# A change to a kernel

A Trainium2 kernel in raw Bass. Each change is traced through the code before it is run; then its result is given, and at the end why.

## The kernel

This version passes the check below. Parts that the changes do not touch are left out, as marked.

~~~python
import numpy as np
import concourse.bass as bass
from concourse import mybir
F32 = mybir.dt.float32
F32R = mybir.dt.float32r
BF16 = mybir.dt.bfloat16
F16 = mybir.dt.float16
I32 = mybir.dt.int32
ALU = mybir.AluOpType
ACT = mybir.ActivationFunctionType
AX = mybir.AxisListType
P = 128
N = 384
NT = N // P
D = 1024
KT = D // P
HALF = 512
E = 12672
ET = E // P
HEADS, HD = 16, 64
EXPERTS, CAP, HID = 8, 120, 4096
# ... lines 22 to 33 stand in the diff
SQ = 4
# ... lines 35 to 49 left out
    at, ends = 0, {}
# ... lines 51 to 57 left out
class Tally:
    def __init__(self, stages):
        self.start, at = {}, 0
# ... lines 61 to 64 left out
    def after(self, name, n=None):
        return self.start[name + ".end"] if n is None else self.start[name] + n
# ... lines 67 to 74 stand in the diff
        at = (sbuf_at[0] + 31) // 32 * 32
        sbuf_at[0] = at + nbytes
        return at
    def place(name, at, shape, dt):
        return nc.alloc_sbuf_tensor_at(name, shape, dt, offset=at)
    def new(name, shape, dt):
        size = 2 if dt in (BF16, F16) else 4
        return place(name, region(int(np.prod(shape[1:])) * size), shape, dt)
# ... lines 83 to 85 left out
    XR = region(12288)
    x = place("x_res", XR, [P, NT, D], F32)
    att_mask = place("att_mask", XR, [P, NT, N], F32)
    wq_t = [place(f"wq_t{i}", XR + 4608 + 2048 * i, [P, HALF], F32) for i in range(3)]
    counts = new("counts", [P, NT, N], F32)
    ident = new("ident", [P, P], F32)
    ones = new("ones", [P, P], F32)
    before = new("before", [P, P], F32)
# ... lines 94 to 96 left out
    node_iota = new("node_iota", [P, N], F16)
# ... lines 98 to 108 left out
    src_f = new("src_f", [P, ET], F32)
# ... lines 110 to 130 left out
    sml = {n: new("sml_" + n, [P, NT, EXPERTS], F32)
           for n in ("logit", "t1", "t2", "oh1", "oh2", "rank", "keep", "prob")}
# ... lines 133 to 139 stand in the diff
    WF = region(32768)
    assert sbuf_at[0] <= nc.sbuf_usable_end, (sbuf_at[0], nc.sbuf_usable_end)
    xn = place("xn", F0, [P, NT, D], F32)
    pair_hi = [place(f"pair_hi{i}", PA[i], [P, KT, N], F32R) for i in range(3)]
    pair_lo = [place(f"pair_lo{i}", PB[i], [P, KT, N], F32R) for i in range(3)]
# ... lines 145 to 150 left out
    key_f = place("key_f", PA[2] + 2048, [P, ET], F32)
# ... lines 152 to 154 left out
    key_diag = [place(f"key_diag{i}", PA[2] + 4096 + 1536 * i, [P, N], F32) for i in range(3)]
# ... lines 156 to 166 left out
    att_s = [place(f"att_s{i}", PB[0] + 4608 * i, [P, NT, N], F32) for i in range(2)]
    att_t = [place(f"att_t{i}", PB[2] + 4608 * i, [P, NT, N], F32) for i in range(2)]
# ... lines 169 to 177 stand in the diff
    gnn = place("gnn", PA[2], [P, NT, HALF], F32)
    g_c = place("g_c", PB[2], [P, NT, N], F32)
# ... lines 180 to 191 left out
    y_sb = place("y_sb", PA[2] + 8192, [P, D], F32)
# ... lines 193 to 196 left out
    give_t = place("give_t", PB[0] + 8192, [P, N], F32)
    ct = place("ct", WF + 24576, [P, NT, N], F32)
    h2 = place("h2", PA[1], [P, NT, D], F32)
    mix_a = [place(f"mix_a{i}", PA[2] + 1536 * i, [P, N], F32) for i in range(2)]
    mix_b = [place(f"mix_b{i}", PA[2] + 3072 + 1536 * i, [P, N], F32) for i in range(2)]
    mix_hi = [pair_hi[0], pair_hi[1]]
# ... lines 203 to 209 left out
    ohr_src = [place(f"ohr_src{i}", PA[2] + 1536 * i, [P, N], F32R) for i in range(3)]
    ohr_hi = [place(f"ohr_hi{i}", PA[2] + 4608 + 1536 * i, [P, N], F32R) for i in range(3)]
    ohr_lo = [place(f"ohr_lo{i}", PB[2] + 1536 * i, [P, N], F32R) for i in range(3)]
    ew_hi = new("ew_hi", [P, ET], F32R)
# ... lines 214 to 220 stand in the diff
    bank = [nc.alloc_psum_tensor(f"bank{i}", [P, HALF], F32) for i in range(8)]
    S = {}
    def sem(name):
        if name not in S:
            S[name] = nc.alloc_semaphore(name)
        return S[name]
# ... lines 227 to 230 left out
    in_small, x_in, wf_in = sem("in_small"), sem("x_in"), sem("wf_in")
    act_evac, dve_evac = sem("act_evac"), sem("dve_evac")
    var_ready, std_ready, xn_ready = sem("var_ready"), sem("std_ready"), sem("xn_ready")
    pe_bank = sem("pe_bank")
# ... lines 235 to 243 stand in the diff
        n = u // 2
        act.wait_ge(raw_full[n % RAW], 16 * (n // RAW + 1) + it * (16 * per // 2 // RAW))
        if u >= SPL:
            act.wait_ge(unit_used, u - SPL + 1 + it * per)
        act.activation(w_hi[u % SPL][:], raw[n % RAW][:, u % 2, :], ACT.Copy).then_inc(hi_done, 1)
    def split_lo(dve, u, it=0, per=0):
# ... lines 250 to 256 left out
    def mm2(pe, o, lh, ll, r, start, stop):
        pe.matmul(o, lh, r, start=start, stop=False)
# ... lines 259 to 264 stand in the diff
        t_end = [MOE_END[("U", j + 1)] for j in range(HCH - 1)] + [MOE_END[("D", HCH - 3)]]
        def sem(self, n):
            return sem("moe_" + n)
# ... lines 268 to 278 left out
        name, chunks, units, blocks, end = "ffn3", 6, FFN3_UNITS, FFN3_BLOCKS, FFN3_END
        w, sw, per, gb, func = P, P // 2, 2, (0, 3), ACT.Silu
        t_end = [FFN3_END[("U", j + 1)] for j in range(5)] + [FFN3_END[("D", 3)]]
        def sem(self, n):
            return sem("f3_" + n)
# ... lines 284 to 301 left out
    moe, ffn3 = Moe(), Ffn3()
    moe.xe_hi, moe.xe_lo = xe_hi, xe_lo
    ffn3.xe_hi, ffn3.xe_lo = x3_hi, x3_lo
    @block.sync
    def _(sp):
        def load(n, dst, src, it=0, per=0, inc=16):
            if n >= RAW:
                sp.wait_ge(lo_done, 2 * (n - RAW) + 2 + it * 2 * per)
            sp.dma_start(dst, src).then_inc(raw_full[n % RAW], inc)
        def square(name, w):
            v = w.rearrange("(a k p) (h n) -> h a p k n", p=P, k=4, n=HALF)
            for i in range(SQ):
# ... lines 314 to 319 stand in the diff
        sp.dma_start(wf[:], a["wf"].rearrange("(t p) c -> p t c", p=P)).then_inc(wf_in, 16)
# ... lines 321 to 323 left out
        for i in range(2):
# ... lines 325 to 330 stand in the diff
        fc_v = a["c_fc"].rearrange("e (a k p) (h n) -> e h a p k n", p=P, k=4, n=HALF)
# ... lines 332 to 345 left out
        sp.dma_start(proj_b[:], a["pb"]).then_inc(sem("pb_in"), 16)
        sp.dma_start(down_b[:], a["bd"]).then_inc(sem("bd_in"), 16)
# ... lines 348 to 395 left out
    def _(pool):
        pool.memset(ident[:], 0.0).then_inc(sem("pool_set"), 1)
        pool.memset(ones[:], 1.0).then_inc(sem("pool_set"), 1)
        pool.memset(ones_bf[:], 1.0).then_inc(sem("pool_set"), 1)
        pool.memset(row_sel[:], 0.0).then_inc(sem("pool_set"), 1)
        pool.memset(zeros_bf[:], 0.0).then_inc(consts, 1)
        pool.wait_ge(sem("pool_set"), 4)
        pool.affine_select(out=ident[:], in_=ident[:], compare_op=ALU.not_equal, fill=1.0, base=0,
                           pattern=[[-1, P]], channel_multiplier=1).then_inc(consts, 1)
        pool.affine_select(out=before[:], in_=ones[:], compare_op=ALU.is_gt, fill=0.0, base=0,
                           pattern=[[1, P]], channel_multiplier=-1).then_inc(consts, 1)
        pool.affine_select(out=before_bf[:], in_=ones_bf[:], compare_op=ALU.is_gt, fill=0.0, base=0,
                           pattern=[[1, P]], channel_multiplier=-1).then_inc(consts, 1)
        pool.affine_select(out=row_sel[:], in_=row_sel[:], compare_op=ALU.not_equal, fill=1.0, base=0,
                           pattern=[[1, EXPERTS], [0, P]], channel_multiplier=-1).then_inc(consts, 1)
        kw = dict(allow_small_or_imprecise_dtypes=True)
        pool.iota(node_iota[:], [[1, N]], base=0, channel_multiplier=0, **kw).then_inc(consts, 1)
        pool.iota(slot_iota[:], [[1, P]], base=0, channel_multiplier=0, **kw).then_inc(consts, 1)
# ... lines 414 to 424 stand in the diff
            act.dma_start(dst, src).then_inc(sem(s), 16)
# ... lines 426 to 443 left out
        at = [0]
# ... lines 445 to 461 left out
        def t_stage(name, dst, bias):
            b = unit_of(name)
            for h in range(2):
                hi_upto(b + 4 * h + 8)
                act.wait_ge(unit_used, b + 4 * h + 4)
                for o in range(4 * h, 4 * h + 4):
                    act.activation(dst[:, o, :], bank[o][:, 0:N], ACT.Identity,
                                   bias=bias[:, o:o + 1]).then_inc(act_evac, 1)
# ... lines 470 to 513 left out
        for kt in range(HALF // P):
# ... lines 515 to 539 left out
        def expert_act(L, e, last=False):
# ... lines 541 to 565 left out
        at[0] = unit_of("w2") + SPL
        layer_std(4)
        transposed_in("t4", pair_hi[0])
# ... lines 569 to 575 stand in the diff
                           scale=one_minus[("mu_r", "mu_k")[m]][:, kt:kt + 1]).then_inc(sem("mix_a"), 1)
# ... lines 577 to 591 stand in the diff
            act.wait_ge(unit_used, b + 4 * h + 4)
# ... lines 593 to 618 left out
        act.activation(sml["t2"][:], sml["t1"][:], ACT.Exp).then_inc(sem("sm_exp"), 1)
# ... lines 620 to 624 left out
    def _(dve):
        links = [0]
        def link(ins):
            links[0] += 1
            ins.then_inc(sem("dve_link"), 1)
            dve.wait_ge(sem("dve_link"), links[0])
        at = [0]
        def lo_upto(u):
# ... lines 633 to 646 stand in the diff
                    ins = dve.bn_stats(stats[:, nt, 6 * h:6 * h + 6], x[:, nt, h * HALF:(h + 1) * HALF])
# ... lines 648 to 662 left out
        def t_stage(name, hi, lo, bias):
            b = unit_of(name)
            for h in range(2):
                lo_upto(b + 4 * h + 8)
                for o in range(4 * h, 4 * h + 4):
# ... lines 668 to 707 stand in the diff
        dve.wait_ge(sem("tw_neg"), 1)
# ... lines 709 to 711 left out
        dve.wait_ge(x_in, 16)
# ... lines 713 to 721 left out
# ... lines 722 to 735 stand in the diff
                    t = bass.ds(9 * it + (3 * b + c), 1)
# ... lines 737 to 739 left out
        dve.wait_ge(sem("key_cmp"), ET // 3 + 3)
# ... lines 741 to 781 left out
# ... lines 782 to 788 stand in the diff
        lo_upto(unit_of("wiv"))
        def n_stage(name, done, stage_at=None):
            b = unit_of(name)
            for h in range(2):
                lo_upto(b + 4 * h + 8)
                dve.wait_ge(unit_used, b + 4 * h + 4)
                for nt in range(NT):
                    done(nt, h, bank[4 * h + nt]).then_inc(dve_evac, 1)
        def add_bias(dst, row):
# ... lines 798 to 805 stand in the diff
# ... lines 806 to 817 left out
        for h in range(HEADS):
# ... lines 819 to 826 left out
# ... lines 827 to 832 stand in the diff
                cols = slice(h * HALF, (h + 1) * HALF)
# ... lines 834 to 837 left out
        dve.wait_ge(x_in, 32)
        n_stage("wo", add_x_bias(brow[1]))
# ... lines 840 to 847 stand in the diff
                dve.wait_ge(pe_bank, PE_BANK.after(name, kt + 1))
# ... lines 849 to 884 left out
        for nt in range(NT):
            dve.tensor_tensor(gnn[:, nt, :], bank[nt][:], brow[1][:, 0:HALF], ALU.add).then_inc(dve_evac, 1)
        dve.wait_ge(dve_evac, DVE_EVAC.after("w1"))
        for nt in range(NT):
# ... lines 889 to 920 left out
        for nt in range(NT):
# ... lines 922 to 932 left out
        def spread(c):
            return col[c][:].unsqueeze(2).broadcast_to([P, NT, EXPERTS])
# ... lines 935 to 937 left out
            link(dve.tensor_tensor(sml["t1"][:], src[:], spread(m), ALU.is_equal))
            link(dve.tensor_tensor(sml["t1"][:], sml["t1"][:], pick, ALU.mult))
            link(dve.tensor_reduce(col["nmax"][:], sml["t1"][:], AX.X, ALU.max))
            link(dve.tensor_tensor(oh[:], sml["t1"][:], spread("nmax"), ALU.is_equal))
# ... lines 942 to 944 left out
        link(dve.scalar_tensor_tensor(sml["t2"][:], sml["oh1"][:], -BIG, sml["logit"][:], ALU.mult, ALU.add))
# ... lines 946 to 956 left out
        ranks = bank[1][:, 0:NT * 16].rearrange("p (t e) -> p t e", t=NT)
# ... lines 958 to 960 left out
        link(dve.scalar_tensor_tensor(sml["t1"][:], ranks[:, :, 0:EXPERTS], 1.0, sml["keep"][:], ALU.add, ALU.mult))
        link(dve.tensor_tensor(sml["prob"][:], sml["keep"][:], spread("p1"), ALU.mult))
        link(dve.tensor_tensor(sml["rank"][:], ranks[:, :, EXPERTS:16],
                               tot_sb[:].unsqueeze(1).broadcast_to([P, NT, EXPERTS]), ALU.add))
        link(dve.scalar_tensor_tensor(sml["keep"][:], sml["rank"][:], float(CAP), sml["oh2"][:], ALU.is_lt, ALU.mult))
        link(dve.scalar_tensor_tensor(sml["t2"][:], sml["rank"][:], 1.0, sml["keep"][:], ALU.add, ALU.mult))
        by_expert = lambda t: t[:, 0:EXPERTS, :].rearrange("p e t -> p t e")
        dve.scalar_tensor_tensor(by_expert(rank_e), sml["t1"][:], -1.0, sml["t2"][:], ALU.add, ALU.add)
        link(dve.tensor_tensor(sml["keep"][:], sml["keep"][:], spread("p2"), ALU.mult))
# ... lines 970 to 976 stand in the diff
            if not first:
# ... lines 978 to 983 left out
        def make_give(L, e):
            for nt in range(NT):
                for k in range(L.per):
                    i = bass.ds(L.per * e + k, 1)
# ... lines 988 to 1002 stand in the diff
                dve.tensor_tensor(L.xe_lo[:, 4 * g:4 * g + 4, :],
# ... lines 1004 to 1012 stand in the diff
                cols = slice(h * HALF, (h + 1) * HALF)
# ... lines 1014 to 1016 left out
        def expert_dve(L, e, last=False):
            ub = unit_of(L.name)
            for v in range(L.units):
# ... lines 1020 to 1042 left out
                if v == L.units - 1:
                    dve.wait_ge(unit_used, (ub + v + 1) + L.units * e)
                    for k in range(L.per):
                        rows = slice(k * 64, k * 64 + 64) if L.per == 2 else slice(0, L.w)
                        for h in range(2):
                            dve.tensor_copy(y_sb[rows, h * HALF:(h + 1) * HALF], bank[4 + 2 * k + h][rows, :]) \
# ... lines 1049 to 1055 stand in the diff
        add_results(moe, EXPERTS)
        at[0] = unit_of("w2") + SPL
        dve.wait_ge(moe.sem("comb_dve"), 6 * EXPERTS + 6)
# ... lines 1059 to 1062 left out
        for h in range(2):
            for nt in range(NT):
                cols = slice(h * HALF, (h + 1) * HALF)
                dve.wait_ge(pe_bank, PE_BANK.after("agg2", NT * h + nt + 1))
                dve.scalar_tensor_tensor(x[:, nt, cols], bank[3 * h + nt][:], dis["out2"][:, nt:nt + 1],
                                         x[:, nt, cols], ALU.mult, ALU.add).then_inc(dve_evac, 1)
        dve.wait_ge(dve_evac, DVE_EVAC.after("agg2"))
        for n in ("mu_r", "mu_k"):
            dve.tensor_scalar(one_minus[n][:], bias_cols[n][:], -1.0, 1.0, ALU.mult, ALU.add)
# ... lines 1072 to 1080 stand in the diff
                dve.scalar_tensor_tensor(mix_b[i % 2][:], bank[kt][:, 0:N],
                                         bias_cols[("mu_r", "mu_k")[m]][:, kt:kt + 1], mix_a[i % 2][:],
                                         ALU.mult, ALU.add).then_inc(sem("mix_b"), 1)
                dve.wait_ge(sem("mix_hi"), i + 1)
                dve.tensor_tensor(pair_lo[m][:, kt, :], mix_b[i % 2][:], pair_hi[m][:, kt, :].bitcast(F32),
                                  ALU.subtract).then_inc(sem("mix_lo"), 1)
# ... lines 1087 to 1101 left out
        dve.wait_ge(dve_evac, DVE_EVAC.after("wvv"))
# ... lines 1103 to 1105 left out
        with dve.Fori(0, ET // 3) as it:
# ... lines 1107 to 1113 stand in the diff
                                  ALU.is_equal, ALU.mult).then_inc(sem("ohr_ready"), 1)
        dve.wait_ge(pe_bank, PE_BANK.after("wt"))
# ... lines 1116 to 1153 left out
        dve.tensor_tensor(sml["t1"][:], sml["logit"][:], spread("m1"), ALU.subtract).then_inc(sem("sm_in"), 1)
        dve.wait_ge(sem("sm_exp"), 1)
        link(dve.tensor_reduce(col["sum"][:], sml["t2"][:], AX.X, ALU.add))
        link(dve.reciprocal(col["rec"][:], col["sum"][:]))
# ... lines 1158 to 1191 stand in the diff
        expert_dve(ffn3, GROUPS - 1, last=True)
        add_results(ffn3, GROUPS)
    @block.tensor
# ... lines 1195 to 1212 stand in the diff
                            w = slice(kk * HALF + o * P, kk * HALF + (o + 1) * P)
                            kt = 2 * j + kk
# ... lines 1215 to 1227 stand in the diff
                        w = slice(kk * HALF, (kk + 1) * HALF)
                        for nt in range(NT):
                            n = slice(nt * P, (nt + 1) * P)
                            ins = mm3(pe, bank[4 * h + nt][:], xh[:, kt, n], xl[:, kt, n],
# ... lines 1232 to 1239 stand in the diff
                pe.wait_ge(sem("key_diag"), 3 * it + (b + 1))
                pe.wait_ge(sem("key_cmp"), 3 * it + (b + 1))
                pe.matmul(bank[b][:, 0:N], ones[:], key_diag[b][:], start=True, stop=True).then_inc(pe_bank, 1)
        pe.wait_ge(sem("key_cmp"), ET // 3 + 3)
# ... lines 1244 to 1306 left out
        for h in range(HEADS):
# ... lines 1308 to 1315 left out
            if h:
# ... lines 1317 to 1326 stand in the diff
            for j in range(i, KT):
# ... lines 1328 to 1331 left out
                if i != j:
# ... lines 1333 to 1341 stand in the diff
            for nt in range(NT):
                for kt in range(KT):
# ... lines 1344 to 1352 stand in the diff
                ins = pe.transpose(bank[4 + m][:, st * P:(st + 1) * P], counts[:, st, m * P:(m + 1) * P], ident[:])
            ins.then_inc(pe_bank, 1)
        pe.wait_ge(dve_evac, DVE_EVAC.after("t2"))
# ... lines 1356 to 1358 left out
        for kt in range(HALF // P):
# ... lines 1360 to 1364 left out
        for nt in range(NT):
# ... lines 1366 to 1391 left out
        def logits(name, w):
# ... lines 1393 to 1396 left out
            ins.then_inc(pe_bank, 1)
        def small_T(src, b):
            for nt in range(NT):
# ... lines 1400 to 1413 stand in the diff
        pe.wait_ge(sem("oh_ready2"), 2)
        for nt in range(NT):
# ... lines 1416 to 1420 left out
                            start=(t == 0), stop=(t == NT - 1))
# ... lines 1422 to 1430 stand in the diff
                for k in range(4):
# ... lines 1432 to 1442 left out
        def combine(L, e, ks=range(6)):
# ... lines 1444 to 1450 left out
        def expert_pe(L, e, last=False):
# ... lines 1452 to 1493 left out
            for kind, j in L.blocks:
# ... lines 1495 to 1508 left out
                else:
                    down(j)
# ... lines 1511 to 1526 stand in the diff
                for dt in range(NT):
# ... lines 1528 to 1538 stand in the diff
        pe.wait_ge(dve_evac, DVE_EVAC.after("wvv"))
        for m in range(NT):
            ins = zero(m, True)
        ins.then_inc(sem("ohr_used"), 3)
# ... lines 1543 to 1548 stand in the diff
                    ins = pe.matmul(bank[m][:, 0:N], s, ohr_lo[b][:], start=False, stop=False, skip_group_check=True)
                ins.then_inc(sem("ohr_used"), 1)
# ... lines 1551 to 1556 left out
        ins.then_inc(pe_bank, 1)
        pe.wait_ge(sem("wt_norm"), 3)
        for kt in range(KT):
            for st in range(NT):
# ... lines 1561 to 1586 stand in the diff
        expert_pe(ffn3, GROUPS - 1, last=True)
# ... lines 1588 to 1592 left out
    cols = lambda v: c(_np.asarray(v).reshape(-1, P).T)
# ... lines 1594 to 1634 left out
~~~

## The check

Each version is built for the chip and then run in the instruction-level simulator with its race detector on. The run must end, and the outputs must be finite and agree with the reference within bounds. A version can fail by a data race, a semaphore race, a deadlock, NaN or inf, wrong values, a read of memory that it has not written, or a refusal by the build. The simulator fills memory that was never written with NaN and refuses most reads of bytes that still belong to an earlier tile.

## Change 1, to the kernel above

~~~diff
--- before.py
+++ after.py
@@ -22,12 +22,15 @@
 SMALL_LOADS = 18
 HCH = HID // HALF
 GROUPS, SLOTS, F3 = 4, 48, 2730
+LIFT, TRIFLE = 2.0 ** 64, 2.0 ** -100
 CH3 = [456] * 5 + [450]
 OFF3 = [sum(CH3[:j]) for j in range(6)]
 ROUNDS = 4
+MIX = [(0, 0)] + [p for kt in range(1, KT) for p in ((kt, 0), (kt - 1, 1))] + [(KT - 1, 1)]
 EPS = 1e-5
 BIG = 1e30
 FP6_MAX, FP6_EPS = 7.5, 1e-30
+QCHUNKS = 2 * KT
 MAGIC = 1.5 * 2 ** 20
 EXP0 = 28
 GROUP_A = 51
@@ -67,8 +70,8 @@
 ACT_EVAC = Tally([("t0", 8), ("wq", 8), ("wk", 8), ("wiq", 8), ("wv", 8), ("wik", 8), ("to", 8), ("t1", 4),
                   ("t2", 8), ("t3", 4), ("t4", 8), ("wr", 6), ("wkk", 8), ("agg3", 8), ("t7", 4)])
 DVE_EVAC = Tally([("t0", 8), ("wq", 8), ("wk", 8), ("wv", 8), ("wiv", 6), ("to", 8), ("wo", 6), ("t1", 4),
-                  ("ffn", 6), ("t2", 8), ("w1", 3), ("t3", 4), ("pb", 6), ("t4", 8), ("w2", 6), ("agg2", 6),
-                  ("wkk", 8), ("wvv", 6), ("agg3", 8), ("w3", 6), ("t7", 4), ("bd", 6)])
+                  ("ffn", 6), ("t2", 8), ("w1", 3), ("t3", 4), ("t4", 8), ("w2", 6), ("agg2", 6),
+                  ("wkk", 8), ("wvv", 6), ("agg3", 8), ("w3", 6), ("t7", 4)])
 def program(nc, a, out):
     sbuf_at = [nc.sbuf_base]
     def region(nbytes):
@@ -133,7 +136,6 @@
     rank_e = new("rank_e", [P, EXPERTS + 2, NT], F32)
     prob_e = new("prob_e", [P, EXPERTS + 2, NT], F32)
     oh_bf = new("oh_bf", [P, NT, 2 * EXPERTS], BF16)
-    prob_t = new("prob_t", [EXPERTS, N], F32)
     F0 = region(12288)
     PA = [region(12288) for _ in range(3)]
     PB = [region(12288) for _ in range(3)]
@@ -169,9 +171,11 @@
     att_o = place("att_o", PA[1], [P, NT, D], F32)
     wf = place("wf", WF, [P, KT, D], F32)
     xdT = place("xdT", PA[1], [P, KT, N], F32)
+    wf_scale = new("wf_scale", [P, QCHUNKS * 16], F32)
     q_scale = new("q_scale", [P, D // 32], F32)
     q_rec = new("q_rec", [P, D // 32], F32)
-    xq_t = [place(f"xq_t{i}", PB[2] + 4096 * i, [P, D], F32) for i in range(3)]
+    xq_t = [place(f"xq_t{i}", PB[2] + 4096 * i, [P, D], F32) for i in range(2)]
+    xq_pool = [place(f"xq_pool{i}", PB[0] + 4096 * i, [P, D], F32) for i in range(2)]
     gnn_t = place("gnn_t", WF, [P, HALF // P, N], F32)
     proj_b = place("proj_b", WF + 16384, [EXPERTS, D], F32)
     down_b = place("down_b", WF + 20480, [EXPERTS, D], F32)
@@ -214,7 +218,7 @@
     ew_lo = new("ew_lo", [P, ET], F32)
     cmp_t = place("cmp_t", PA[2], [P, 2 * NT, N], F32)
     cmp_r = new("cmp_r", [P, 2, EXPERTS, NT], F32)
-    before3 = place("before3", PB[2], [P, NT, N], F32)
+    earlier3 = place("earlier3", PB[2], [P, NT, N], F32)
     s_t = place("s_t", PB[2] + 4608, [EXPERTS, N], F32)
     tot_sb = new("tot_sb", [P, EXPERTS], F32)
     assert sbuf_at[0] <= nc.sbuf_usable_end, (sbuf_at[0], nc.sbuf_usable_end)
@@ -235,9 +239,9 @@
     out_done = sem("out_done")
     PE_BANK = Tally([("t0", 8), ("edge_keys", ET // 3), ("codes_a", 1), ("codes_b", 1), ("to", 8),
                      ("wfT", 36), ("t1", 8), ("ffn", 6), ("t2", 8), ("ctT", 3), ("t3", 8),
-                     ("logits", 1), ("ranks", 1), ("probT", 1), ("pb", 6), ("t4", 8), ("agg2", 6), ("t5", 8),
+                     ("logits", 1), ("ranks", 1), ("probT", 1), ("t4", 8), ("agg2", 6), ("t5", 8),
                      ("wt", 1), ("win", 1), ("agg3", 8), ("t7", 8), ("logits3", 1), ("sT", 1), ("cmp", 8),
-                     ("gT", 1), ("bd", 6)])
+                     ("gT", 1)])
     def unit_of(name, n=0):
         return 2 * PIECE[name] + n
     def split_hi(act, u, it=0, per=0):
@@ -259,6 +263,50 @@
         return pe.matmul(o, ll, r, start=False, stop=stop)
     block_cm = nc.Block()
     block = block_cm.__enter__()
+    QFRONT, QSTEPS = 5, 13
+    def quant_step(eng, link, i, src, scale, magic, near, fused=True):
+        w = src.shape[1]
+        nb = w // 32
+        magic, near = magic[:, 0:w], near[:, 0:w] if near is not None else None
+        blocks = src.rearrange("p (b c) -> p b c", c=32)
+        spread = lambda v: v.unsqueeze(2).broadcast_to([P, nb, 32])
+        if i == 0:
+            link(eng.tensor_reduce(scale, blocks, AX.X, ALU.max, apply_absolute_value=True))
+        elif i == 1:
+            link(eng.tensor_scalar(scale, scale, 1.0 / FP6_MAX, FP6_EPS, ALU.mult, ALU.max))
+        elif i == 2:
+            link(eng.reciprocal(q_rec[:, 0:nb], scale))
+        elif i == 3:
+            link(eng.tensor_tensor(blocks, blocks, spread(q_rec[:, 0:nb]), ALU.mult))
+        elif i == 4:
+            link(eng.tensor_scalar(magic.bitcast(I32), src.bitcast(I32), 0x7F800000, None, ALU.bitwise_and))
+        elif i == 5:
+            link(eng.tensor_scalar(magic, magic, 1.0, MAGIC, ALU.max, ALU.mult))
+        elif i == 6:
+            link(eng.tensor_tensor(near, src, magic, ALU.add))
+        elif i == 7:
+            link(eng.tensor_tensor(near, near, magic, ALU.subtract))
+        elif i == 8:
+            link(eng.tensor_tensor(src, near, src, ALU.subtract))
+        elif i == 9:
+            if fused:
+                link(eng.scalar_tensor_tensor(src, src, 16 * MAGIC, magic, ALU.mult, ALU.is_ge))
+            else:
+                link(eng.tensor_scalar(src, src, 16 * MAGIC, None, ALU.mult))
+                link(eng.tensor_tensor(src, src, magic, ALU.subtract))
+        elif i == 10:
+            if fused:
+                link(eng.scalar_tensor_tensor(src, src, -1.0 / (8 * MAGIC), magic, ALU.mult, ALU.mult))
+            else:
+                link(eng.tensor_scalar(src, src, 0.0, -1.0 / (8 * MAGIC), ALU.is_ge, ALU.mult))
+                link(eng.tensor_tensor(src, src, magic, ALU.mult))
+        elif i == 11:
+            link(eng.tensor_tensor(near, near, src, ALU.add))
+        else:
+            link(eng.tensor_tensor(blocks, near.rearrange("p (b c) -> p b c", c=32), spread(scale), ALU.mult))
+    def weight_chunk(c):
+        return (wf[:, c // 2, (c % 2) * HALF:(c % 2 + 1) * HALF], wf_scale[:, c * 16:(c + 1) * 16],
+                wq_t[c % 2], wq_t[2])
     class Moe:
         name, chunks, units, blocks, end = "moe", HCH, MOE_UNITS, MOE_BLOCKS, MOE_END
         w, sw, per, gb, func = CAP, CAP, 1, (6, 7), ACT.Gelu
@@ -314,6 +362,9 @@
                 n = PIECE[name] + i
                 load(n, raw[n % RAW][:].rearrange("p s (k n) -> p (s k) n", n=HALF), v[i // 2, i % 2])
         sp.dma_start(x[:], a["x"].rearrange("(t p) c -> p t c", p=P)).then_inc(x_in, 16)
+        sp.wait_ge(sem("edges_in"), 5 * 16)
+        sp.wait_ge(x_in, 16)
+        sp.wait_ge(in_small, 16 * SMALL_LOADS)
         for name in ("wq", "wk"):
             square(name, a[name])
         sp.wait_ge(sem("mask_done"), 1)
@@ -325,6 +376,7 @@
             n = PIECE["w1"] + i
             load(n, raw[n % RAW][:].rearrange("p s (k n) -> p (s k) n", n=HALF), w1_v[i])
         sp.wait_ge(sem("o_ready"), HEADS)
+        sp.wait_ge(sem("wq_done"), QCHUNKS)
         sp.dma_start(x[:], a["x"].rearrange("(t p) c -> p t c", p=P)).then_inc(x_in, 16)
         sp.wait_ge(dve_evac, DVE_EVAC.after("wiv"))
         sp.dma_start(brow[0][:], a["bf"].partition_broadcast(P)).then_inc(sem("bf_in"), 16)
@@ -414,11 +466,36 @@
         pool.iota(pick_iota[:], [[-1, EXPERTS]], base=EXPERTS, channel_multiplier=0, **kw).then_inc(consts, 1)
         pool.iota(exp_i[:, 0:GROUP_A], [[4, GROUP_A]], base=EXP0, channel_multiplier=0).then_inc(consts, 1)
         pool.iota(exp_i[:, GROUP_A:ET], [[4, ET - GROUP_A]], base=EXP0, channel_multiplier=0).then_inc(consts, 1)
+        pool.wait_ge(sem("keys_ready"), 1)
+        for i in range(ET // 3):
+            if i >= 3:
+                pool.wait_ge(pe_bank, PE_BANK.after("edge_keys", i - 2))
+            for c in range(3):
+                ins = pool.tensor_scalar(key_diag[i % 3][:, c * P:(c + 1) * P], ident[:],
+                                         key_f[:, 3 * i + c:3 * i + c + 1], None, ALU.mult)
+            ins.then_inc(sem("key_diag"), 1)
+        links = [0]
+        def link(ins):
+            links[0] += 1
+            ins.then_inc(sem("pool_link"), 1)
+            pool.wait_ge(sem("pool_link"), links[0])
+        for c in range(QCHUNKS):
+            pool.wait_ge(sem("wq_front"), c + 1)
+            for i in range(QFRONT, QSTEPS):
+                quant_step(pool, link, i, *weight_chunk(c), fused=False)
+            pool.engine_nop().then_inc(sem("wq_done"), 1)
+        pool.wait_ge(sem("xq_front"), 1)
+        for i in range(QFRONT, QSTEPS):
+            quant_step(pool, link, i, xn[:, 0, :], wf_scale[:, 0:D // 32], *xq_pool, fused=False)
+        pool.engine_nop().then_inc(sem("xd_ready"), 1)
+        for t in range(ET):
+            pool.wait_ge(sem("ohr_used"), t + 1)
+            pool.tensor_scalar(ohr_src[t % 3][:], node_iota[:], src_f[:, t:t + 1], None, ALU.is_equal)                 .then_inc(sem("ohr_src_ready"), 1)
         pool.wait_ge(dve_evac, DVE_EVAC.after("w3"))
-        pool.memset(before3[:], 1.0).then_inc(sem("pool_set"), 1)
+        pool.memset(earlier3[:], -TRIFLE).then_inc(sem("pool_set"), 1)
         pool.wait_ge(sem("pool_set"), 5)
-        pool.affine_select(out=before3[:], in_=before3[:], compare_op=ALU.is_gt, fill=0.0, base=0,
-                           pattern=[[P, NT], [-1, N]], channel_multiplier=1).then_inc(sem("before3_ready"), 1)
+        pool.affine_select(out=earlier3[:], in_=earlier3[:], compare_op=ALU.is_gt, fill=0.0, base=0,
+                           pattern=[[P, NT], [-1, N]], channel_multiplier=1).then_inc(sem("earlier3_ready"), 1)
     @block.scalar
     def _(act):
         def small(dst, src, s="in_small"):
@@ -569,7 +646,7 @@
         hi_upto(unit_of("w2") + 12)
         layer_std(5)
         def mix_prev(m, kt):
-            i = KT * m + kt
+            i = MIX.index((kt, m))
             if i >= 2:
                 act.wait_ge(sem("mix_b"), i - 1)
             act.activation(mix_a[i % 2][:, 1:N], bank[kt][:, 0:N - 1], ACT.Copy,
@@ -577,15 +654,13 @@
         act.wait_ge(sem("mix_zero"), 1)
         act.wait_ge(pe_bank, PE_BANK.after("t5", 1))
         mix_prev(0, 0)
-        for m in range(2):
-            for kt in range(KT):
-                i = KT * m + kt
-                if i + 1 < 2 * KT:
-                    if m == 0 and kt + 1 < KT:
-                        act.wait_ge(pe_bank, PE_BANK.after("t5", kt + 2))
-                    mix_prev((i + 1) // KT, (i + 1) % KT)
-                act.wait_ge(sem("mix_b"), i + 1)
-                act.activation(mix_hi[m][:, kt, :], mix_b[i % 2][:], ACT.Copy).then_inc(sem("mix_hi"), 1)
+        for i in range(2 * KT):
+            kt, m = MIX[i]
+            if i + 1 < 2 * KT:
+                act.wait_ge(pe_bank, PE_BANK.after("t5", MIX[i + 1][0] + 1))
+                mix_prev(MIX[i + 1][1], MIX[i + 1][0])
+            act.wait_ge(sem("mix_b"), i + 1)
+            act.activation(mix_hi[m][:, kt, :], mix_b[i % 2][:], ACT.Copy).then_inc(sem("mix_hi"), 1)
         b = unit_of("wr")
         for h in range(2):
             hi_upto(b + 4 * h + 8)
@@ -633,14 +708,18 @@
             while at[0] < u:
                 split_lo(dve, at[0])
                 at[0] += 1
-                quantised_weight(6)
-        qat = [None]
+                quantised_weight(1 + at[0] % 2)
+        fronts = [None]
         def quantised_weight(steps):
-            for i in range(steps):
-                if qat[0] is not None and qat[0] < 2 * KT * QSTEPS:
-                    c = qat[0] // QSTEPS
-                    quant_step(qat[0], wf[:, c // 2, (c % 2) * HALF:(c % 2 + 1) * HALF], wq_t)
-                    qat[0] += 1
+            for _ in range(steps):
+                if fronts[0] is not None and fronts[0] < QCHUNKS * QFRONT:
+                    c, i = fronts[0] // QFRONT, fronts[0] % QFRONT
+                    if i == QFRONT - 1 and c >= 2:
+                        dve.wait_ge(sem("wq_done"), c - 1)
+                    quant_step(dve, link, i, *weight_chunk(c))
+                    if i == QFRONT - 1:
+                        dve.engine_nop().then_inc(sem("wq_front"), 1)
+                    fronts[0] += 1
         def layer_norm(k):
             for nt in range(NT):
                 for h in range(2):
@@ -668,40 +747,6 @@
                     dve.wait_ge(act_evac, ACT_EVAC.after(name, o + 1))
                     dve.scalar_tensor_tensor(lo[:, o, :], bank[o][:, 0:N], bias[:, o:o + 1],
                                              hi[:, o, :].bitcast(F32), ALU.add, ALU.subtract).then_inc(dve_evac, 1)
-        QSTEPS = 13
-        def quant_step(i, src, t):
-            w = src.shape[1]
-            nb = w // 32
-            blocks = src.rearrange("p (b c) -> p b c", c=32)
-            spread = lambda v: v[:, 0:nb].unsqueeze(2).broadcast_to([P, nb, 32])
-            magic, near = t[0][:, 0:w], t[1][:, 0:w]
-            i = i % QSTEPS
-            if i == 0:
-                link(dve.tensor_reduce(q_scale[:, 0:nb], blocks, AX.X, ALU.max, apply_absolute_value=True))
-            elif i == 1:
-                link(dve.tensor_scalar(q_scale[:, 0:nb], q_scale[:, 0:nb], 1.0 / FP6_MAX, FP6_EPS, ALU.mult, ALU.max))
-            elif i == 2:
-                link(dve.reciprocal(q_rec[:, 0:nb], q_scale[:, 0:nb]))
-            elif i == 3:
-                link(dve.tensor_tensor(blocks, blocks, spread(q_rec), ALU.mult))
-            elif i == 4:
-                link(dve.tensor_scalar(magic.bitcast(I32), src.bitcast(I32), 0x7F800000, None, ALU.bitwise_and))
-            elif i == 5:
-                link(dve.tensor_scalar(magic, magic, 1.0, MAGIC, ALU.max, ALU.mult))
-            elif i == 6:
-                link(dve.tensor_tensor(near, src, magic, ALU.add))
-            elif i == 7:
-                link(dve.tensor_tensor(near, near, magic, ALU.subtract))
-            elif i == 8:
-                link(dve.tensor_tensor(src, near, src, ALU.subtract))
-            elif i == 9:
-                link(dve.scalar_tensor_tensor(src, src, 16 * MAGIC, magic, ALU.mult, ALU.is_ge))
-            elif i == 10:
-                link(dve.scalar_tensor_tensor(src, src, -1.0 / (8 * MAGIC), magic, ALU.mult, ALU.mult))
-            elif i == 11:
-                link(dve.tensor_tensor(near, near, src, ALU.add))
-            else:
-                link(dve.tensor_tensor(blocks, near.rearrange("p (b c) -> p b c", c=32), spread(q_scale), ALU.mult))
         dve.wait_ge(sem("edges_in"), 5 * 16)
         dve.wait_ge(consts, 10)
         dve.tensor_scalar(type_t[:], type_w[:], -1.0, None, ALU.mult).then_inc(sem("tw_neg"), 1)
@@ -722,14 +767,10 @@
         dve.wait_ge(sem("tw_ln"), 1)
         link(dve.tensor_scalar(type_sp[:], type_w[:], 0.0, None, ALU.max))
         link(dve.tensor_tensor(type_sp[:], type_sp[:], type_t[:], ALU.add))
+        dve.engine_nop().then_inc(sem("keys_ready"), 1)
         dve.engine_nop().then_inc(sem("key_cmp"), 3)
         lo_upto(4)
         with dve.Fori(0, ET // 9) as it:
-            for b in range(3):
-                for c in range(3):
-                    ins = dve.tensor_scalar(key_diag[b][:, c * P:(c + 1) * P], ident[:],
-                                            key_f[:, bass.ds(9 * it + (3 * b + c), 1)], None, ALU.mult)
-                ins.then_inc(sem("key_diag"), 1)
             for b in range(3):
                 dve.wait_ge(pe_bank, PE_BANK.after("edge_keys", b + 1) + 3 * it)
                 for c in range(3):
@@ -782,7 +823,7 @@
         dve.wait_ge(in_small, 16 * SMALL_LOADS)
         t_stage("wq", pair_hi[1], pair_lo[1], bias_cols["bq"])
         dve.wait_ge(wf_in, 16)
-        qat[0] = 0
+        fronts[0] = 0
         t_stage("wk", pair_hi[2], pair_lo[2], bias_cols["bk"])
         lo_upto(unit_of("wv"))
         t_stage("wv", pair_hi[1], pair_lo[1], bias_cols["bv"])
@@ -798,8 +839,6 @@
             return lambda nt, h, ps: dve.tensor_tensor(dst[:, nt, h * HALF:(h + 1) * HALF], ps[:],
                                                        row[:, h * HALF:(h + 1) * HALF], ALU.add)
         n_stage("wiv", add_bias(v2, brow[0]))
-        quantised_weight(2 * KT * QSTEPS)
-        dve.engine_nop().then_inc(sem("wf_ready"), 1)
         def head_scores(h):
             dve.wait_ge(sem("sc_pe"), h + 1)
             if h >= 2:
@@ -827,6 +866,8 @@
             link(dve.reciprocal(erec[h % 2][:], esum[h % 2][:]))
             if h:
                 head_out(h - 1)
+            quantised_weight(2)
+        quantised_weight(QCHUNKS * QFRONT)
         head_out(HEADS - 1)
         def add_x_bias(row):
             def done(nt, h, ps):
@@ -840,8 +881,12 @@
         dve.wait_ge(dve_evac, DVE_EVAC.after("wo"))
         layer_norm(1)
         dve.wait_ge(xn_ready, 6)
-        for i in range(NT * QSTEPS):
-            quant_step(i, xn[:, i // QSTEPS, :], xq_t)
+        for i in range(QFRONT):
+            quant_step(dve, link, i, xn[:, 0, :], wf_scale[:, 0:D // 32], xq_pool[0], None)
+        dve.engine_nop().then_inc(sem("xq_front"), 1)
+        for nt in range(1, NT):
+            for i in range(QSTEPS):
+                quant_step(dve, link, i, xn[:, nt, :], q_scale[:], xq_t[0], xq_t[1])
         dve.engine_nop().then_inc(sem("xd_ready"), 1)
         def transposed_odd(name, dst):
             for kt in range(1, KT, 2):
@@ -970,7 +1015,6 @@
         dve.tensor_tensor(by_expert(prob_e), sml["prob"][:], sml["keep"][:], ALU.add).then_inc(sem("routed"), 1)
         dve.tensor_tensor(sml["oh1"][:], sml["prob"][:], sml["keep"][:], ALU.add).then_inc(sem("prob_ready"), 1)
         dve.wait_ge(pe_bank, PE_BANK.after("probT"))
-        dve.tensor_copy(prob_t[:], bank[2][0:EXPERTS, 0:N]).then_inc(sem("prob_t_ready"), 1)
         dve.wait_ge(sem("routed"), 1)
         dve.wait_ge(sem("prob_ready"), 1)
         def make_take(L, e, first=False):
@@ -988,15 +1032,7 @@
                     ins = dve.tensor_scalar(give[:, nt, k * L.sw:(k + 1) * L.sw], slot_iota[:, 0:L.sw],
                                             rank_e[:, i, nt], prob_e[:, i, nt], ALU.is_equal, ALU.mult)
             ins.then_inc(L.sem("give"), 1)
-        def add_to_x(name, banks, at0=0):
-            for h in range(2):
-                for nt in range(NT):
-                    cols = slice(h * HALF, (h + 1) * HALF)
-                    dve.wait_ge(pe_bank, PE_BANK.after(name, NT * h + nt + 1))
-                    dve.tensor_tensor(x[:, nt, cols], x[:, nt, cols], bank[banks + 3 * h + nt][:], ALU.add) \
-                        .then_inc(dve_evac, 1)
         make_take(moe, 0, first=True)
-        add_to_x("pb", 0)
         def gathered_low(L, e):
             for g in range(2):
                 dve.wait_ge(L.sem("xe_hi"), 2 * e + (g + 1))
@@ -1004,9 +1040,11 @@
                                   bank[L.gb[g]][:, 0:4 * L.w].rearrange("p (k c) -> p k c", k=4),
                                   L.xe_hi[:, 4 * g:4 * g + 4, :].bitcast(F32), ALU.subtract) \
                     .then_inc(L.sem("xe_lo"), 1)
-        def no_results(L):
+        def biases_first(L, rows):
             dve.memset(y_sb[:], 0.0)
-            dve.memset(give_t[:], 0.0).then_inc(L.sem("y"), 1)
+            link(dve.memset(give_t[:], 0.0))
+            dve.tensor_copy(y_sb[0:EXPERTS, :], rows[:])
+            dve.tensor_copy(give_t[0:EXPERTS, :], bank[2][0:EXPERTS, 0:N]).then_inc(L.sem("y"), 1)
         def add_results(L, e, ks=range(6)):
             for k in ks:
                 nt, h = k // 2, k % 2
@@ -1049,7 +1087,8 @@
                                 .then_inc(L.sem("y"), 1)
                 if not (last and v + SPL >= L.units):
                     L.split_lo(dve, v + SPL, e)
-        no_results(moe)
+        dve.wait_ge(sem("pb_in"), 16)
+        biases_first(moe, proj_b)
         gathered_low(moe, 0)
         with dve.Fori(0, EXPERTS) as e:
             expert_dve(moe, e)
@@ -1072,9 +1111,8 @@
         dve.memset(mix_a[0][:, 0:1], 0.0)
         dve.memset(mix_a[1][:, 0:1], 0.0).then_inc(sem("mix_zero"), 1)
         layer_norm(5)
-        for m in range(2):
-            for kt in range(KT):
-                i = KT * m + kt
+        for kt, m in MIX:
+                i = MIX.index((kt, m))
                 dve.wait_ge(sem("mix_a"), i + 1)
                 if i >= 2:
                     dve.wait_ge(sem("mix_lo"), i - 1)
@@ -1107,7 +1145,6 @@
             for b in range(3):
                 t = bass.ds(3 * it + b, 1)
                 dve.wait_ge(sem("ohr_used"), 3 * it + (b + 1))
-                dve.tensor_scalar(ohr_src[b][:], node_iota[:], src_f[:, t], None, ALU.is_equal)
                 dve.tensor_scalar(ohr_hi[b][:], node_iota[:], dst_f[:, t], ew_hi[:, t].bitcast(F32),
                                   ALU.is_equal, ALU.mult)
                 dve.tensor_scalar(ohr_lo[b][:], node_iota[:], dst_f[:, t], ew_lo[:, t],
@@ -1158,34 +1195,29 @@
         dve.tensor_tensor(sml["prob"][:], sml["t2"][:], spread("rec"), ALU.mult).then_inc(sem("sm_ready"), 1)
         dve.wait_ge(sem("sm_ready"), 1)
         dve.wait_ge(pe_bank, PE_BANK.after("sT"))
-        dve.tensor_copy(s_t[:], bank[1][0:EXPERTS, 0:N]).then_inc(sem("s_t_ready"), 1)
-        dve.wait_ge(sem("before3_ready"), 1)
-        three = lambda v: v.rearrange("p (t c) -> p t c", t=NT)
+        dve.tensor_scalar(sml["rank"][:], sml["prob"][:], LIFT, None, ALU.mult).then_inc(sem("s_t_ready"), 1)
+        dve.tensor_scalar(s_t[:], bank[1][0:EXPERTS, 0:N], LIFT, None, ALU.mult).then_inc(sem("s_t_ready"), 1)
+        dve.wait_ge(sem("earlier3_ready"), 1)
+        dve.wait_ge(sem("s_t_ready"), 2)
         for e in range(EXPERTS):
             dve.wait_ge(pe_bank, PE_BANK.after("cmp", e + 1))
             for nt in range(NT):
-                own = sml["prob"][:, nt, e:e + 1]
-                dve.scalar_tensor_tensor(three(cmp_t[:, nt, :]), three(bank[e][:, 0:N]), own,
-                                         ones[:].unsqueeze(1).broadcast_to([P, NT, P]),
-                                         ALU.is_gt, ALU.mult, accum_out=cmp_r[:, 0, e, nt:nt + 1])
-                ins = dve.scalar_tensor_tensor(cmp_t[:, NT + nt, :], bank[e][:, 0:N], own, before3[:, nt, :],
-                                               ALU.is_equal, ALU.mult, accum_out=cmp_r[:, 1, e, nt:nt + 1])
+                ins = dve.scalar_tensor_tensor(cmp_t[:, (NT * e + nt) % (2 * NT), :], bank[e][:, 0:N],
+                                               sml["rank"][:, nt, e:e + 1], earlier3[:, nt, :],
+                                               ALU.subtract, ALU.is_gt, accum_out=cmp_r[:, 0, e, nt:nt + 1])
             link(ins)
-        link(dve.tensor_tensor(cmp_r[:, 0, :, :], cmp_r[:, 0, :, :], cmp_r[:, 1, :, :], ALU.add))
         link(dve.tensor_scalar(cmp_r[:, 1, :, :], cmp_r[:, 0, :, :], float(SLOTS), 1000.0, ALU.is_ge, ALU.mult))
         dve.tensor_tensor(rank_e[:, 0:EXPERTS, :], cmp_r[:, 0, :, :], cmp_r[:, 1, :, :], ALU.add)
         link(dve.scalar_tensor_tensor(sml["keep"][:], cmp_r[:, 0, :, :].rearrange("p e t -> p t e"), float(SLOTS),
                                       sml["prob"][:], ALU.is_lt, ALU.mult))
         dve.tensor_copy(by_expert(prob_e), sml["keep"][:]).then_inc(sem("chosen"), 1)
         dve.wait_ge(pe_bank, PE_BANK.after("gT"))
-        dve.tensor_copy(prob_t[:], bank[2][0:EXPERTS, 0:N]).then_inc(sem("prob_t_ready"), 1)
         dve.wait_ge(sem("chosen"), 1)
         for i in range(2):
             dve.memset(act_sb[i][:], 0.0)
         make_take(ffn3, 0, first=True)
-        add_to_x("bd", 0)
-        dve.wait_ge(dve_evac, DVE_EVAC.after("bd"))
-        no_results(ffn3)
+        dve.wait_ge(sem("bd_in"), 16)
+        biases_first(ffn3, down_b)
         gathered_low(ffn3, 0)
         with dve.Fori(0, GROUPS - 1) as g:
             expert_dve(ffn3, g)
@@ -1195,18 +1227,28 @@
     def _(pe):
         def unit_wait(u, it=0, per=0):
             pe.wait_ge(lo_done, u + 1 + it * per)
-        def transposes(name, src, free=None):
-            for kt in range(KT):
-                for nt in range(NT):
+        def transposes(src, layer=None):
+            for nt in range(NT):
+                if layer is not None:
+                    pe.wait_ge(xn_ready, NT * layer + nt + 1)
+                for kt in range(KT):
                     ins = pe.transpose(bank[kt][:, nt * P:(nt + 1) * P], src[:, nt, kt * P:(kt + 1) * P], ident[:])
-                ins.then_inc(pe_bank, 1)
-        def t_stage(name, xh, xl, free):
+                    if nt == NT - 1:
+                        ins.then_inc(pe_bank, 1)
+        def parts_ready(name, j, first):
+            if name == "mix":
+                pe.wait_ge(sem("mix_lo"), max(MIX.index((2 * j + 1, 0)), MIX.index((first - 1, 1))) + 1)
+            else:
+                pe.wait_ge(dve_evac, DVE_EVAC.after(name, max(2 * j + 2, first)))
+        def t_stage(name, xh, xl, free, ready=None):
             b = unit_of(name)
             for h in range(2):
                 if free:
                     free(h)
                 for j in range(4):
                     u = b + 4 * h + j
+                    if ready and h == 0:
+                        parts_ready(ready, j, 4)
                     unit_wait(u)
                     for o in range(4):
                         for kk in range(2):
@@ -1215,13 +1257,15 @@
                             ins = mm3(pe, bank[4 * h + o][:, 0:N], w_hi[u % SPL][:, w], w_lo[u % SPL][:, w],
                                       xh[:, kt, :], xl[:, kt, :], start=(kt == 0), stop=(kt == KT - 1))
                     ins.then_inc(unit_used, 1)
-        def n_stage(name, xh, xl, free, halves=2):
+        def n_stage(name, xh, xl, free, halves=2, ready=None):
             b = unit_of(name)
             for h in range(halves):
                 if free:
                     free(h)
                 for j in range(4):
                     u = b + 4 * h + j
+                    if ready and h == 0:
+                        parts_ready(ready, j, NT)
                     unit_wait(u)
                     for kk in range(2):
                         kt = 2 * j + kk
@@ -1232,8 +1276,7 @@
                                       w_hi[u % SPL][:, w], w_lo[u % SPL][:, w], start=(kt == 0), stop=(kt == KT - 1))
                     ins.then_inc(unit_used, 1)
         pe.wait_ge(consts, 10)
-        pe.wait_ge(xn_ready, 3)
-        transposes("t0", xn)
+        transposes(xn, 0)
         pe.wait_ge(dve_evac, DVE_EVAC.after("t0"))
         with pe.Fori(0, ET // 9) as it:
             for b in range(3):
@@ -1317,10 +1360,9 @@
                 values(h - 1)
         values(HEADS - 1)
         pe.wait_ge(sem("o_ready"), HEADS)
-        transposes("to", att_o)
-        pe.wait_ge(dve_evac, DVE_EVAC.after("to"))
-        n_stage("wo", pair_hi[0], pair_lo[0], None)
-        pe.wait_ge(sem("wf_ready"), 1)
+        transposes(att_o)
+        n_stage("wo", pair_hi[0], pair_lo[0], None, ready="to")
+        pe.wait_ge(sem("wq_done"), QCHUNKS)
         pe.wait_ge(dve_evac, DVE_EVAC.after("wo"))
         n = 0
         for i in range(KT):
@@ -1333,9 +1375,9 @@
                     ins = pe.transpose(b[:, P:2 * P], wf[:, j, i * P:(i + 1) * P], ident[:])
                 ins.then_inc(pe_bank, 1)
                 n += 1
-        pe.wait_ge(sem("xd_ready"), 1)
+        pe.wait_ge(sem("xd_ready"), 2)
         pe.wait_ge(sem("wfT_out"), 36)
-        transposes("t1", xn)
+        transposes(xn)
         pe.wait_ge(act_evac, ACT_EVAC.after("t1"))
         pe.wait_ge(dve_evac, DVE_EVAC.after("t1"))
         for h in range(2):
@@ -1344,9 +1386,8 @@
                     ins = pe.matmul(bank[4 * h + nt][:], xdT[:, kt, nt * P:(nt + 1) * P],
                                     wf[:, kt, h * HALF:(h + 1) * HALF], start=(kt == 0), stop=(kt == KT - 1))
                 ins.then_inc(pe_bank, 1)
-        pe.wait_ge(xn_ready, 9)
         pe.wait_ge(dve_evac, DVE_EVAC.after("ffn"))
-        transposes("t2", xn)
+        transposes(xn, 2)
         for m in range(NT):
             pe.wait_ge(dve_evac, DVE_EVAC.after("t2", 4 + m + 1))
             for st in range(NT):
@@ -1400,14 +1441,8 @@
                 ins = pe.matmul(bank[b][0:EXPERTS, nt * P:(nt + 1) * P], src[:, nt, :], ident[:],
                                 start=True, stop=True)
             ins.then_inc(pe_bank, 1)
-        def bias_sum(rows):
-            for h in range(2):
-                for nt in range(NT):
-                    pe.matmul(bank[3 * h + nt][:], prob_t[:, nt * P:(nt + 1) * P], rows[:, h * HALF:(h + 1) * HALF],
-                              start=True, stop=True).then_inc(pe_bank, 1)
-        pe.wait_ge(xn_ready, 12)
         pe.wait_ge(sem("x3"), 1)
-        transposes("t3", xn)
+        transposes(xn, 3)
         pe.wait_ge(act_evac, ACT_EVAC.after("t3"))
         pe.wait_ge(dve_evac, DVE_EVAC.after("t3"))
         logits("logits", gate1)
@@ -1422,9 +1457,6 @@
         ins.then_inc(pe_bank, 1)
         pe.wait_ge(sem("prob_ready"), 1)
         small_T(sml["oh1"], 2)
-        pe.wait_ge(sem("prob_t_ready"), 1)
-        pe.wait_ge(sem("pb_in"), 16)
-        bias_sum(proj_b)
         def gather(L, e):
             pe.wait_ge(L.sem("take"), e + 1)
             for g in range(2):
@@ -1511,16 +1543,13 @@
                     if j == C - 3:
                         turn(C - 1)
         pe.wait_ge(sem("nat_lo_done"), 1)
-        pe.wait_ge(dve_evac, DVE_EVAC.after("pb"))
         gather(moe, 0)
         with pe.Fori(0, EXPERTS) as e:
             expert_pe(moe, e)
         combine(moe, EXPERTS)
-        pe.wait_ge(xn_ready, 15)
         pe.wait_ge(moe.sem("comb_dve"), 6 * EXPERTS + 6)
-        transposes("t4", xn)
-        pe.wait_ge(dve_evac, DVE_EVAC.after("t4"))
-        n_stage("w2", pair_hi[0], pair_lo[0], None)
+        transposes(xn, 4)
+        n_stage("w2", pair_hi[0], pair_lo[0], None, ready="t4")
         pe.wait_ge(dve_evac, DVE_EVAC.after("w2"))
         for h in range(2):
             for nt in range(NT):
@@ -1528,11 +1557,9 @@
                     ins = pe.matmul(bank[3 * h + nt][:], ct[:, dt, nt * P:(nt + 1) * P],
                                     h2[:, dt, h * HALF:(h + 1) * HALF], start=(dt == 0), stop=(dt == NT - 1))
                 ins.then_inc(pe_bank, 1)
-        pe.wait_ge(xn_ready, 18)
         pe.wait_ge(dve_evac, DVE_EVAC.after("agg2"))
-        transposes("t5", xn)
-        pe.wait_ge(sem("mix_lo"), 2 * KT)
-        n_stage("wr", pair_hi[0], pair_lo[0], None)
+        transposes(xn, 5)
+        n_stage("wr", pair_hi[0], pair_lo[0], lambda h: h and pe.wait_ge(sem("mix_lo"), 2 * KT), ready="mix")
         t_stage("wkk", pair_hi[1], pair_lo[1], lambda h: pe.wait_ge(act_evac, ACT_EVAC.after("wr", 3 * h + 3)))
         pe.wait_ge(dve_evac, DVE_EVAC.after("wkk"))
         n_stage("wvv", pair_hi[2], pair_lo[2], None)
@@ -1543,6 +1570,7 @@
         with pe.Fori(0, ET // 3) as it:
             for b in range(3):
                 pe.wait_ge(sem("ohr_ready"), 3 * it + (b + 1))
+                pe.wait_ge(sem("ohr_src_ready"), 3 * it + (b + 1))
                 for m in range(NT):
                     s = ohr_src[b][:, m * P:(m + 1) * P]
                     pe.matmul(bank[m][:, 0:N], s, ohr_hi[b][:], start=False, stop=False, skip_group_check=True)
@@ -1561,26 +1589,20 @@
                 ins = pe.matmul(bank[kt][:, 0:N], xn[:, st, kt * P:(kt + 1) * P], wtmat[:, st, :],
                                 start=(st == 0), stop=(st == NT - 1))
             ins.then_inc(pe_bank, 1)
-        pe.wait_ge(dve_evac, DVE_EVAC.after("agg3"))
-        n_stage("w3", pair_hi[0], pair_lo[0], None)
-        pe.wait_ge(xn_ready, 24)
+        n_stage("w3", pair_hi[0], pair_lo[0], None, ready="agg3")
         pe.wait_ge(dve_evac, DVE_EVAC.after("w3"))
-        transposes("t7", xn)
+        transposes(xn, 7)
         pe.wait_ge(act_evac, ACT_EVAC.after("t7"))
         pe.wait_ge(dve_evac, DVE_EVAC.after("t7"))
         logits("logits3", gate3)
         pe.wait_ge(sem("sm_ready"), 1)
         small_T(sml["prob"], 1)
-        pe.wait_ge(sem("s_t_ready"), 1)
+        pe.wait_ge(sem("s_t_ready"), 2)
         for e in range(EXPERTS):
             pe.matmul(bank[e][:, 0:N], row_sel[:, e, :], s_t[:], start=True, stop=True).then_inc(pe_bank, 1)
         pe.wait_ge(sem("chosen"), 1)
         small_T(sml["keep"], 2)
-        pe.wait_ge(sem("prob_t_ready"), 2)
-        pe.wait_ge(sem("bd_in"), 16)
-        bias_sum(down_b)
         pe.wait_ge(sem("nat_lo_done"), 2)
-        pe.wait_ge(dve_evac, DVE_EVAC.after("bd"))
         gather(ffn3, 0)
         with pe.Fori(0, GROUPS - 1) as g:
             expert_pe(ffn3, g)
~~~

### Trace

1. Hunks in order.
- Adds `LIFT`, `TRIFLE`, `MIX`, `QCHUNKS` = 16.
- `DVE_EVAC` and `PE_BANK` lose `pb` and `bd`.
- `prob_t` goes. `wf_scale` [128,256] and `xq_pool` (PB[0]) arrive. `before3` becomes `earlier3`.
- `quant_step` is shared between engines, and `weight_chunk` is new.
- SP gains waits on `edges_in`, `x_in`, `in_small`, `wq_done`.
- Pool takes over `key_diag`, quantiser steps 5 to 12 and `ohr_src`. `earlier3` holds -TRIFLE.
- The ACT mix loop follows `MIX`.
- DVE runs steps 0 to 4, increments `keys_ready`, `wq_front`, `xq_front`, and follows `MIX`. `biases_first` replaces `add_to_x`. The ranking uses one compare.
- PE: `transposes` loops nt outermost, `parts_ready` is new, `xd_ready` and `s_t_ready` are awaited at 2, `ohr_src_ready` is awaited, `bias_sum` goes.

2. `key_diag` on Pool, ET//3 = 33 trips. Can Pool overwrite slot i%3 while PE reads it?
- Trip 3 waits `after("edge_keys", 1)`, the completion of matmul 0, the reader of slot 0.
- Trip 32 waits count 30, matmul 29, slot 2.
- PE waits `key_diag >= 3*it+b+1`, at most 33, which matches 33 increments.
- `ident` was written by Pool itself. `keys_ready` comes from DVE after `dve.wait_ge(consts, 10)`, which orders that write.
- The writer of `key_f` is left out. Linked DVE instructions precede the `keys_ready` increment.

3. Weight quantiser.
- Chunk c uses magic `wq_t[c % 2]`. DVE writes it at step 4, and for c >= 2 only after `wq_done >= c-1`. For c=2 that is Pool's chunk 0, for c=15 chunk 13: the same slot each time.
- `wq_t[2]` is Pool's alone and `q_rec` is DVE's alone. Scales are 16 disjoint columns per chunk.
- Every Pool step is linked. The Trainium skill, "GPSIMD Engine Reference", warns that consecutive Pool instructions are no barrier, and the link wait supplies one.
- `wq_t` lies inside XR, so the reload of `x` is a hazard. `sp.wait_ge(sem("wq_done"), QCHUNKS)` closes it.
- Is there a cycle? All 80 front steps are issued by the end of `quantised_weight(QCHUNKS * QFRONT)`, before `head_out(HEADS - 1)`. Pool needs only `wq_front` once the key loop has ended. No cycle forms.

4. Unfused arithmetic. `src*16M - magic >= 0` has the same truth value as `src*16M >= magic`. The flag is then multiplied by -1/(8M) and by `magic`, the same product as in the fused form.

5. Activation quantiser.
- `xq_pool` overlays `pair_lo[0]`, which `wo` reads. DVE writes it after `dve_evac >= after("wo")`, and those evacuations follow `unit_used`.
- `wf_scale[:, 0:32]` is rewritten after `x_in >= 32`, whose DMA waited for `wq_done` 16.
- Pool works on `xn[:, 0]` while DVE works on tiles 1 and 2 with `xq_t` and `q_scale`. These are disjoint.
- `xd_ready` gets one increment from each engine and PE waits for 2, which needs both.

6. `ohr_src`.
- PE adds 3 to `ohr_used` after zeroing, which follows `after("wvv")`, so `pair_hi[2]` is free.
- t=0..2 pass at 3. t=3 needs 4, the matmuls on slot 0. t=98 needs 99 = 3+96, trip 95, slot 2.
- PE waits `ohr_src_ready` per trip.
- All Pool operands are in SBUF. On a float32r output, or `max` and `is_ge` in a Pool `tensor_scalar`, the Trainium skill does not say. This remains a build risk that the printed lines cannot settle.

7. `transposes`.
- `xn_ready >= 3*layer+nt+1` ends at 3, 9, 12, 15, 18, 24, the old constants.
- The nt=0 pass touches all eight banks. The bank-free waits (`ffn`, `x3`, `comb_dve`, `agg2`, `w3`) still precede the call.
- Bank kt is signalled at its nt=2 write, 8 increments in all, and PE then writes only higher banks while readers take lower ones.
- The Trainium skill, "PSUM — Partial Sum Buffer", says a clearing write resets bits and not data, so earlier columns survive.

8. `parts_ready` for `to`, `t4`, `agg3`.
- At h=0 PE writes banks 0 to 2. j=0 waits for max(2,3) = 3 evacuations, which covers those banks and kt 0 and 1.
- j=1, 2, 3 wait for 4, 6, 8, so h=1 (banks 4 to 6) starts after all eight.
- The evacuation loops are left out. This step takes their counts as running in kt order.

9. `MIX`.
- Banks by index are 0,1,0,2,1,3,2,4,...,7,6,7. Neighbours always differ.
- ACT's read i+1 waits `mix_b >= i`, so it overlaps only DVE's read i, on another bank.
- For `wr`, j=0 waits max(1,6)+1 = 7, which covers both reads of banks 0 to 2. j=1 needs (3,0) at index 5, so 7 again. j=2 waits 10 and j=3 waits 14.
- h=1 waits 16 before it writes banks 4 to 6.

10. `biases_first`.
- It reads `bank[2]` after the `probT` or `gT` wait, and reads `rows` after `pb_in` or `bd_in`.
- With `prob_t_ready` gone, can PE overwrite bank 2 first? `gather` uses `gb` (6,7) or (0,3). Bank 0 and 3 compare reads end before `chosen`.
- `xe_lo` is incremented only after `biases_first` in DVE order. The expert matmuls that consume it are left out.
- The linked memset precedes both copies, and the `y` increment count is unchanged.
- The formerly all-zero combine now gives prob times bias from rows 0 to 7. `comb_dve` at 6*8+6 confirms a ninth combine for `moe`. The body of `combine` is left out.

11. Ranking.
- Both sides are scaled by 2^64, which is exact.
- `earlier3` keeps -2^-100 where p+128*nt-j > 0 and is 0 elsewhere. A tie counts only for earlier j, a larger value always counts, and a smaller one never does: the smallest normal-range gap, lifted, exceeds 2^-100.
- `rank` and `s_t` are covered by `s_t_ready >= 2` on both DVE and PE, which also frees bank 1.
- `cmp_t` slots alternate 0 to 2 and 3 to 5, with a link per expert.
- The old `accum_out` summed under op1 = mult, so the sum did not come from op1.

12. SP's early waits need the small loads to be issued without weight data. Those ACT lines are left out. For space, 1024 bytes are added and 1536 removed.

13. Weighing. No printed line shows an unordered access, a count mismatch or a cycle. The open risks are a build refusal of a Pool operand form, then an unseen dependence on a removed wait or tally name. The riskiest new access is the Pool quantiser's use of `wq_t` inside the `x` region, closed by `sp.wait_ge(sem("wq_done"), QCHUNKS)`. The forecast is a pass.

Verdict before the run: it passes the check (chance of passing: 64 in 100).

### Result

The version passed the check.

## Why change 1 passed

A near version failed with a data race:

~~~text
PsumBankConflict: PSUM bank conflict (core 0): DVE READ(bank0) and the earlier Activation READ(bank0) both use PSUM bank 0, partitions 0-31, and nothing orders them: the earlier instruction is Activation instruction #1210 and engine DVE is only synchronized with Activation instructions through #1209.
Prior Instruction I-2953 : ACT Activation wait:S[pe_bank]>=138 out=[dt.float32@mix_a1_224_set+1:[[384, 128], [1, 383]]] in=[dt.float32@bank0_set:[[512, 128], [1, 383]], 0, dt.float32@om_mu_k_85_set:[[8, 128], [1, 1]], 0] func=ActivationFunctionType.Copy  update:S[mix_a]++1
[cut]
~~~

From that version to this one (the hunks that bear on the fault; 2 others are left out):

~~~diff
--- before.py
+++ after.py
@@ -27,4 +27,5 @@
 OFF3 = [sum(CH3[:j]) for j in range(6)]
 ROUNDS = 4
+MIX = [(0, 0)] + [p for kt in range(1, KT) for p in ((kt, 0), (kt - 1, 1))] + [(KT - 1, 1)]
 EPS = 1e-5
 BIG = 1e30
@@ -648,5 +647,5 @@
         layer_std(5)
         def mix_prev(m, kt):
-            i = 2 * kt + m
+            i = MIX.index((kt, m))
             if i >= 2:
                 act.wait_ge(sem("mix_b"), i - 1)
@@ -657,8 +656,8 @@
         mix_prev(0, 0)
         for i in range(2 * KT):
-            kt, m = i // 2, i % 2
+            kt, m = MIX[i]
             if i + 1 < 2 * KT:
-                act.wait_ge(pe_bank, PE_BANK.after("t5", (i + 1) // 2 + 1))
-                mix_prev((i + 1) % 2, (i + 1) // 2)
+                act.wait_ge(pe_bank, PE_BANK.after("t5", MIX[i + 1][0] + 1))
+                mix_prev(MIX[i + 1][1], MIX[i + 1][0])
             act.wait_ge(sem("mix_b"), i + 1)
             act.activation(mix_hi[m][:, kt, :], mix_b[i % 2][:], ACT.Copy).then_inc(sem("mix_hi"), 1)
@@ -1113,7 +1112,6 @@
         dve.memset(mix_a[1][:, 0:1], 0.0).then_inc(sem("mix_zero"), 1)
         layer_norm(5)
-        for kt in range(KT):
-            for m in range(2):
-                i = 2 * kt + m
+        for kt, m in MIX:
+                i = MIX.index((kt, m))
                 dve.wait_ge(sem("mix_a"), i + 1)
                 if i >= 2:
@@ -1240,5 +1238,5 @@
         def parts_ready(name, j, first):
             if name == "mix":
-                pe.wait_ge(sem("mix_lo"), 2 * max(2 * j + 2, first))
+                pe.wait_ge(sem("mix_lo"), max(MIX.index((2 * j + 1, 0)), MIX.index((first - 1, 1))) + 1)
             else:
                 pe.wait_ge(dve_evac, DVE_EVAC.after(name, max(2 * j + 2, first)))
@@ -1562,5 +1560,5 @@
         pe.wait_ge(dve_evac, DVE_EVAC.after("agg2"))
         transposes(xn, 5)
-        n_stage("wr", pair_hi[0], pair_lo[0], None, ready="mix")
+        n_stage("wr", pair_hi[0], pair_lo[0], lambda h: h and pe.wait_ge(sem("mix_lo"), 2 * KT), ready="mix")
         t_stage("wkk", pair_hi[1], pair_lo[1], lambda h: pe.wait_ge(act_evac, ACT_EVAC.after("wr", 3 * h + 3)))
         pe.wait_ge(dve_evac, DVE_EVAC.after("wkk"))
~~~

The riskiest place is the mix loop, where ACT and DVE both read `bank[kt]`. The Trainium skill, "PSUM — Partial Sum Buffer", states the deciding rule: two engines on one bank and quadrant at once collide, reads against reads included. The message applies the same rule.

ACT issues `mix_prev` for index i+1 before `act.wait_ge(sem("mix_b"), i + 1)`, so that read can overlap DVE's read i. `MIX` gives banks 0,1,0,2,1,3,2,4,3,5,4,6,5,7,6,7, so neighbours differ. The wait `act.wait_ge(sem("mix_b"), i - 1)` covers all earlier DVE reads. The original kernel had the same overlap and was protected by `i = KT * m + kt`, which also separates neighbours.

The near version used `i = 2 * kt + m`, giving banks 0,0,1,1 and so on. I-2953 writes `mix_a1` from `bank0` with `om_mu_k`, so it is index 1. Its wait `pe_bank>=138` is `after("t5", 1)`, 137+1, and `if i >= 2` skips the `mix_b` wait. The message cuts the DVE instruction, but it says DVE is synchronized only through #1209, one Activation instruction before #1210. That fits index 0's `scalar_tensor_tensor`, which waits only for `mix_a >= 1`; index 1's read waits for `mix_a >= 2`, which I-2953 itself supplies.

The new order moves the last read of bank 6 to index 14, beyond the largest `parts_ready` count of 14 increments. `pe.wait_ge(sem("mix_lo"), 2 * KT)` covers it before h=1 (removal not run). The simulator pass settles nothing about the chip.

The trace in hindsight. Step 9 decided it: its bank sequence, the single overlap with DVE's read i, and the counts 7, 7, 10, 14, 16 all recount. Step 13 named `wq_t` as the riskiest access, whereas the near run failed on the bank order of step 9.

Steps 2, 8, 10 and 12 rested on left-out lines: the `key_f` writer, the evacuation order, `combine` with the expert matmuls, and ACT's small loads. Step 11's remark on `accum_out` was an inference from the old code.

The pass settles, for build and simulator, the Pool operand forms doubted in step 6, the removed tally names, and SP's early waits.

To carry over. When a pipelined loop in which ACT and DVE read the same PSUM banks is reordered, list the bank for each index and check that every pair of reads the waits allow to overlap falls on different banks. Then recount the PE waits that free those banks under the new order.
